# A change to a kernel

A Trainium2 kernel in raw Bass. Each change is traced through the code before it is run; then its result is given, and at the end why.

## The inputs

From the reference program:

~~~python
kernel_name = 'mk_seq_preln_d1_jaxref_r8_8e1583'
~~~

The reference program's inputs, by name, type and shape:

~~~text
L0_attn_x: float32 [16, 256, 128]
L0_attn_Wq: float32 [128, 128]
L0_attn_bq: float32 [128]
L0_attn_Wk: float32 [128, 128]
L0_attn_bk: float32 [128]
L0_attn_Wv: float32 [128, 128]
L0_attn_bv: float32 [128]
L0_attn_Wo: float32 [128, 128]
L0_attn_bo: float32 [128]
L0_ffn_Wg: float32 [128, 8]
L0_ffn_Ws1: float32 [128, 256]
L0_ffn_Ws3: float32 [128, 256]
L0_ffn_Ws2: float32 [256, 128]
L0_ffn_We1: float32 [8, 128, 256]
L0_ffn_We3: float32 [8, 128, 256]
L0_ffn_We2: float32 [8, 256, 128]
~~~

## The kernel

This version passes the check below. Parts that the changes do not touch are left out, as marked.

~~~python
from contextlib import ExitStack
import concourse.bass as bass
from concourse import mybir
ALU = mybir.AluOpType
ACT = mybir.ActivationFunctionType
AX = mybir.AxisListType
F32 = mybir.dt.float32
F32R = mybir.dt.float32r
P = 128
NB = 16
S = 256
D = 128
H = 16
DH = 8
G = 4
J = 4
TT = S // P
NT = NB * TT
F = 256
FH = F // P
NE = 8
NEX = NE + 1
GB = (6, 6, 4)
NG = len(GB)
GT = tuple(b * TT for b in GB)
GT0 = tuple(sum(GT[:g]) for g in range(NG))
GTX = max(GT)
SLOTS = tuple(2 * t + NE - 1 for t in GT)
# ... lines 29 to 37 left out
CH = 512
NCH = NB * S // CH
CT = CH // P
KA = 96
KB = 104
NBUF = 3
SCALE = float(DH) ** -0.5
EPS = 1e-5
C_ROPE = 0
C_IDENT = C_ROPE + 2 * S
C_MASK = C_IDENT + P
C_BEFORE = C_MASK + J
C_ONES = C_BEFORE + P
C_FULL = C_ONES + P
# ... lines 52 to 58 stand in the diff
        def sem(name):
            return ctx.enter_context(nc.semaphore(name))
        X = sb("X", [P, NT, D])
# ... lines 62 to 82 stand in the diff
        late = sb("late", [P, 3 * S])
        HL = sb("HL", [P, 2, 2, S], F32R)
        QK = sb("QK", [P, NBUF, 2, G, S], F32R)
        KZ = sb("KZ", [P, NBUF, G, J, S], F32R)
        VX = sb("VX", [P, NBUF, TT, H, 32])
        MX = sb("MX", [P, TT, H])
        MHL = sb("MHL", [P, TT, G, 2, J], F32R)
        MT = sb("MT", [32, S], F32R)
        PR = sb("PR", [P, 8, TT, S])
        UT = sb("UT", [P, G, S])
        rden = sb("rden", [P, TT, H])
        XF = sb("XF", [P, NB * S])
        XN2 = sb("XN2", [P, NT, D])
        GE = sb("GE", [P, NT, NE])
        GW = sb("GW", [P, NT, 2])
# ... lines 98 to 102 left out
        xn2 = tok[:, 2 * P:4 * P].rearrange("p (a d) -> p a d", a=TT)
# ... lines 104 to 109 stand in the diff
        XT = tok[:, 0:3 * P].rearrange("p (n t) -> p n t", n=3)
        YS = late[:, :].rearrange("p (n a d) -> p n a d", n=2, a=TRI)
        vx_flat = VX[:, :, :, :, :].rearrange("p n a h c -> p (n a h c)")
        SIL = vx_flat[:, 0:2 * CH].rearrange("p (n t) -> p n t", n=2)
        HID = vx_flat[:, 2 * CH:6 * CH].rearrange("p (n q t) -> p n q t", n=2, q=FH)
        TSIL = vx_flat[:, 0:2 * F].rearrange("p (n f) -> p n f", n=2)
        THID = vx_flat[:, 2 * CH:2 * CH + 3 * F].rearrange("p (n f) -> p n f", n=3)
        WB = [vx_flat[:, at:at + 2 * F] for at in (2 * CH + 3 * F, 2 * CH + 5 * F, 2 * F)]
        NY = NT // 2
        Y = PR[:, :, :, :].rearrange("p n a t -> p (n a t)").rearrange("p (t k d) -> p t k d", t=NY, k=2)
# ... lines 120 to 133 left out
        ps = ctx.enter_context(nc.psum_tensor("ps", [P, 8, 512], F32))
        SA, SB, PU, PM = 0, 2, 5, 6
# ... lines 136 to 138 left out
        ld = sem("ld")
        wld = sem("wld")
# ... lines 141 to 147 stand in the diff
        xn2_ok = sem("xn2_ok")
        xt_ok = sem("xt_ok")
        xnT_ok = sem("xnT_ok")
        q_ok = sem("q_ok"); k_ok = sem("k_ok"); v_ok = sem("v_ok")
# ... lines 152 to 157 stand in the diff
        sa_ok = sem("sa_ok")
        mx_ok = sem("mx_ok")
        mh_ok = sem("mh_ok"); ml_ok = sem("ml_ok")
        mt_ok = sem("mt_ok")
        mts_ok = sem("mts_ok")
        sh_ok = [sem(f"sh_ok{g}") for g in range(G)]
        sb_ok = sem("sb_ok")
        ex_ok = sem("ex_ok")
        pv_ok = sem("pv_ok")
        ut_ok = sem("ut_ok")
        un_ok = sem("un_ok")
        rd_ok = sem("rd_ok")
        att_ok = sem("att_ok")
# ... lines 171 to 178 left out
        zero_st = sem("zero_st")
        rt = sem("rt")
        sel_ok = sem("sel_ok"); rm_ok = sem("rm_ok"); rv_ok = sem("rv_ok")
# ... lines 182 to 194 left out
        UP, TX, TD, RM = 0, (3, 6), 4, 7
        NUP, NTD = 3, 2
        SG, SU, SY = 0, 2, 4
        rope = cst[:, C_ROPE:C_ROPE + 2 * S].rearrange("p (a t) -> p a t", a=2)
        ident = cst[:, C_IDENT:C_IDENT + P]
        def mask(j):
            return cst[:, C_MASK + j:C_MASK + j + 1]
        before = cst[:, C_BEFORE:C_BEFORE + P]
        ones = cst[:, C_ONES:C_ONES + P]
        later = cst[:, C_LATER:C_LATER + NE].rearrange("p (o e) -> p o e", o=1)
        xs_v = [a.rearrange("(j p) d -> p j d", p=P) for a in xs]
        ys_v = [a.rearrange("(j p) d -> p j d", p=P) for a in ys]
# ... lines 207 to 219 stand in the diff
            return (0 <= i + 2 < NB, 0 <= i + 1 < NB, 0 <= i < NB, 0 <= i - 1 < NB, 0 <= i - 2 < NB)
# ... lines 221 to 232 left out
        def _(sp):
            def load_tokens(n):
                lo, hi = XLOADS[n:n + 2]
                sp.dma_start(X[:, lo:hi, :], x_v[:, lo:hi, :]).then_inc(xld[n], 16)
            load_tokens(0)
            sp.dma_start(cst[:, :], const).then_inc(cst_ld, 16)
            sp.dma_start(wraw[:, 0:4, :], w_att[:, 0:4 * D].rearrange("p (n d) -> p n d", n=4)).then_inc(wqk_ld, 16)
# ... lines 240 to 247 stand in the diff
                front, _, scores, _, _ = has
                if scores:
                    sp.wait_ge(mts_ok, i + 1)
                    for g in range(G):
                        sp.dma_start(QK[KA:KB, ph, 0, g, :].bitcast(F32), MT[8 * g:8 * g + 8, :].bitcast(F32)).then_inc(sh_ok[g], 16)
                if front:
                    f, pf = i + 2, (ph + 2) % NBUF
                    flat = HL[:, :, :, :].rearrange("p a b t -> p (a b) t")
                    def stack(g, r):
                        q, k = ((0, 2), (1, 2), (0, 3))[r]
                        sp.dma_start(QK[32 * r:32 * r + 32, pf, :, g, :].bitcast(F32),
                                     flat[32 * g:32 * g + 32, q:k + 1:k - q, :].bitcast(F32)).then_inc(qk_ok[g], 16)
# ... lines 260 to 300 left out
            def store(c):
                if SH1 <= c < EARLY:
                    sp.wait_ge(yr_ok, c + 1)
                else:
                    sp.wait_ge(cb_ok, 2 * c + 2)
                sp.dma_start(out_v[:, c * CT:(c + 1) * CT, :], X[:, c * CT:(c + 1) * CT, :]).then_inc(out_ok, 16)
            for c in range(NCH):
                store(c)
            sp.wait_ge(out_ok, 16 * NCH)
        @block.gpsimd
        def _(pool):
# ... lines 312 to 327 stand in the diff
                pool.indirect_dma_start(
                    out=xs[g][:, :], in_=XN2[:, t, :], in_offset=None,
                    out_offset=bass.IndirectOffsetOnAxis(ap=SLOT[:, t, k:k + 1].bitcast(mybir.dt.uint32), axis=0),
# ... lines 331 to 337 stand in the diff
                if t >= NY and k == 0 and t % CT == 0:
                    pool.wait_ge(cb_ok, 2 * ((t - NY) // CT) + 2)
                pool.indirect_dma_start(
                    out=Y[:, t % NY, k, :], out_offset=None, in_=ys[g][:, :],
                    in_offset=bass.IndirectOffsetOnAxis(ap=SLOT[:, t, k:k + 1].bitcast(mybir.dt.uint32), axis=0),
# ... lines 343 to 352 stand in the diff
                pool.tensor_tensor(rc[:, :, :], rc[:, :, :], rs[:, :, :], op=ALU.add).then_inc(rot_ok, 1)
            def low_part(f):
                pool.wait_ge(hi_ok, f + 1)
                pool.tensor_tensor(HL[:, :, 1, :], rc[:, :, :], HL[:, :, 0, :].bitcast(F32),
                                   op=ALU.subtract).then_inc(lo_ok, 1)
            def pad_keys(f, pf, g):
# ... lines 359 to 361 left out
                for j in range(1, J):
                    last = pool.tensor_scalar(KZ[:, pf, g, j, :], QK[:, pf, 1, g, :].bitcast(F32),
                                              mask(j), 1.0, ALU.mult, ALU.mult)
                last.then_inc(kz_ok, 1)
            def keep_tokens(t):
                pool.wait_ge(xf_ok, t + 1)
                pool.tensor_copy(XF[:, bass.ds(t * S, S)], xf)
                pool.tensor_copy(XN2[:, tiles(t), :], xn2).then_inc(keep_ok, 1)
            def iteration(i, ph, has, _):
                front, _, _, _, gates = has
                dyn = not isinstance(i, int)
# ... lines 373 to 379 stand in the diff
                if not dyn and i == -2:
                    pool.wait_ge(xn_ok, 1)
                    first_root(1)
                f, pf = i + 2, (ph + 2) % NBUF
# ... lines 384 to 412 stand in the diff
                for n in range(2 * GT[g]):
                    scatter(g, n)
            pool.wait_ge(pv_ok, NB * G)
# ... lines 416 to 422 left out
        def _(act):
            def norm_apply(b, src, dst, r, n, ready, done):
                act.wait_ge(ready, b + 1)
                for a in range(TT):
                    last = act.activation(dst[:, a, :], src[:, a, :], ACT.Identity, bias=n[:, a:a + 1],
                                          scale=r[:, a:a + 1])
                last.then_inc(done, 1)
# ... lines 430 to 436 left out
            def iteration(i, ph, has, _):
# ... lines 438 to 458 left out
                def hi_part():
                    f = i + 2
                    act.wait_ge(rot_ok, f + 1)
                    if not isinstance(i, int) or f >= 1:
                        for g in range(G):
                            act.wait_ge(qk_ok[g], 16 * STACKS * f)
# ... lines 465 to 474 stand in the diff
                    act.activation(GE[:, tiles(t), :], ps[:, PM, 0:TT * NE].rearrange("p (a e) -> p a e", a=TT),
                                   ACT.Exp, scale=-1.0).then_inc(ge_ok, 1)
                def att_evac():
                    t = i - 1
                    act.wait_ge(at_ok, t + 1)
                    act.activation(attT[:, :], ps[:, PM + 1, 0:S], ACT.Copy).then_inc(atT_ok, 1)
                def first_apply():
                    act.wait_ge(xt_ok, i + 3)
# ... lines 483 to 492 stand in the diff
                for slot in range(H):
                    if slot < J:
                        if tail:
                            exp_head(i - 1, (ph - 1) % NBUF, H - J + slot)
                    elif scores:
# ... lines 498 to 507 stand in the diff
                        first_apply()
                    if slot == 11 and tail:
# ... lines 510 to 540 left out
            def rows_out(i):
# ... lines 542 to 544 left out
                act.wait_ge(td_ok, i + 1)
# ... lines 546 to 552 stand in the diff
            for i in range(NTILES):
# ... lines 554 to 561 left out
                shared(c)
# ... lines 563 to 588 stand in the diff
                ins.then_inc(rt, 1)
                dve.wait_ge(rt, steps[0])
            def route_top(g):
                n, rows = GT[g], slice(GT0[g], GT0[g] + GT[g])
                (gate, hot_0, hot_1, sel, _), (_, scan_b) = route_buffers(g)
                dve.wait_ge(ge_ok, sum(GB[:g + 1]))
# ... lines 595 to 607 left out
            def route_weights(g):
                n, rows = GT[g], slice(GT0[g], GT0[g] + GT[g])
                _, (_, scan_b) = route_buffers(g)
                both = scan_b.rearrange("p t e -> p (t e)")[:, 0:n].rearrange("p (t o) -> p t o", o=1)
                step(dve.tensor_tensor(both[:, :, 0], GW[:, rows, 0], GW[:, rows, 1], op=ALU.add))
                step(dve.reciprocal(both[:, :, 0], both[:, :, 0]))
                step(dve.scalar_tensor_tensor(GW[:, rows, :], GW[:, rows, :], 1.0 / 3.0, both.broadcast_to([P, n, 2]),
                                              op0=ALU.mult, op1=ALU.mult))
# ... lines 616 to 636 left out
            def route_starts(g):
                n = GT[g]
                scan_a, scan_b, tiles_a, tiles_b, _ = slot_buffers(g)
                filled = wide(g)[:, 0:NE * n].rearrange("p (e k) -> p e k", e=NE)
                full = cst[:, C_FULL:C_FULL + n].rearrange("p (o k) -> p o k", o=1)
                lead = NE // 2
                dve.memset(tiles_a[:, 0:lead], 0.0)
                dve.memset(tiles_b[:, 0:lead], 0.0)
                count = scan_a[:, LEAD + n - 1, :].rearrange("p (e o) -> p e o", o=1)
                step(dve.tensor_tensor(filled, count.broadcast_to([P, NE, n]), full.broadcast_to([P, NE, n]), op=ALU.is_gt))
                step(dve.tensor_reduce(tiles_a[:, lead:], filled, op=ALU.add, axis=AX.X))
                for k, (a, b) in enumerate(((tiles_a, tiles_b), (tiles_b, tiles_a), (tiles_a, tiles_b))):
                    step(dve.tensor_tensor(b[:, lead:], a[:, lead:], a[:, lead - (1 << k):lead + NE - (1 << k)], op=ALU.add))
            def route_slots(g):
                n, rows = GT[g], slice(GT0[g], GT0[g] + GT[g])
                (gate, hot_0, hot_1, _, pos), _ = route_buffers(g)
                scan_a, scan_b, _, tiles_b, spot = slot_buffers(g)
                lead = NE // 2
                first = tiles_b[:, lead - 1:lead + NE - 1].rearrange("p (o e) -> p o e", o=1)
                step(dve.scalar_tensor_tensor(scan_b[:, LEAD:, :], first.broadcast_to([P, n, NE]), float(P),
                                              scan_a[:, LEAD - 1:LEAD + n - 1, :], op0=ALU.mult, op1=ALU.add))
                step(dve.tensor_tensor(pos, pos, scan_b[:, LEAD:, :], op=ALU.add))
                for k, hot in enumerate((hot_0, hot_1)):
                    step(dve.tensor_tensor(gate, hot, pos, op=ALU.mult))
                    step(dve.tensor_reduce(spot[:, :, k], gate, op=ALU.add, axis=AX.X))
                dve.tensor_copy(SLOT[:, rows, :], spot).then_inc(slot_ok, 1)
            def route_owners(g):
                slots = SLOTS[g]
                _, _, _, tiles_b, _ = slot_buffers(g)
                placed = wide(g)[0:1, 0:slots * NE].rearrange("p (j e) -> p j e", j=slots)
                owner = wide(g)[0:1, 576:576 + slots]
                slot_no = cst[0:1, C_SLOT:C_SLOT + slots].rearrange("p (j o) -> p j o", o=1)
                end = tiles_b[0:1, NE // 2:].rearrange("p (o e) -> p o e", o=1)
                step(dve.tensor_tensor(placed, slot_no.broadcast_to([1, slots, NE]), end.broadcast_to([1, slots, NE]),
                                       op=ALU.is_ge))
                step(dve.tensor_reduce(owner, placed, op=ALU.add, axis=AX.X))
                dve.tensor_scalar(EID[:, SLOT0[g]:SLOT0[g] + slots], owner, float(NE - 1), None, ALU.min).then_inc(eid_ok, 1)
            def iteration(i, ph, has, lowest):
                front, maxima, scores, tail, gates = has
                more = not isinstance(i, int) or i + 4 < NB
                def reduce(u):
                    if not maxima:
                        return
                    a = i + 1
                    if u == 0 and (not isinstance(i, int) or a >= 1):
                        dve.wait_ge(ml_ok, a)
                    dve.wait_ge(sa_ok, a * H + u + 1)
                    hp, qt = u // 2, u % 2
                    dve.tensor_reduce(MX[:, qt, 2 * hp:2 * hp + 2],
                                      ps[:, SA + u % 2, :].rearrange("p (h k) -> p h k", h=2),
                                      op=ALU.max, axis=AX.X).then_inc(mx_ok, 1)
                def rope_mul(n, wait, bank_, done):
# ... lines 689 to 692 left out
                    dve.scalar_tensor_tensor(rc[:, n, :], ps[:, PM + bank_, 0:S], bcol[:, 2 * n:2 * n + 1],
# ... lines 694 to 731 stand in the diff
                    dve.wait_ge(wo_ok, t + 1)
                    dve.wait_ge(bo_ok, t + 1)
                    dve.tensor_tensor(X[:, tiles(t), :], ps[:, PM, 0:S].rearrange("p (a d) -> p a d", a=TT),
                                      X[:, tiles(t), :], op=ALU.add).then_inc(x2_ok, 1)
                def split_maxima():
# ... lines 737 to 739 left out
                    if maxima:
                        dve.wait_ge(mx_ok, a * H + H)
                        if not isinstance(i, int) or a >= 1:
                            dve.wait_ge(mt_ok, a)
# ... lines 744 to 754 stand in the diff
                if isinstance(i, int) and i == -2:
                    statistics(1)
                    means(1)
# ... lines 758 to 764 stand in the diff
                    if not isinstance(i, int) or i >= 3:
# ... lines 766 to 777 stand in the diff
                reduce(4)
# ... lines 779 to 795 stand in the diff
                reduce(13)
                if more:
                    means(i + 4)
                if tail:
                    residual()
                reduce(14)
# ... lines 802 to 813 stand in the diff
                    n = c * FH + q
# ... lines 815 to 861 left out
            for c in range(2, SH1):
                residual(c - 2)
# ... lines 864 to 870 stand in the diff
                if i + 2 < NTILES:
# ... lines 872 to 892 left out
        def _(pe):
# ... lines 894 to 910 left out
            def count_routes(g, bank_):
                n = GT[g] * NE
                flat = route_buffers(g)[0][3].rearrange("p t e -> p (t e)")
                mm(ps[:, bank_, 0:n], before, flat, start=True, stop=True)
                mm(ps[:, bank_, n:2 * n], ones, flat, start=True, stop=True).then_inc(rm_ok, 1)
            def iteration(i, ph, has, _):
                front, maxima, scores, tail, gates = has
                dyn = not isinstance(i, int)
                f, t, gt = i + 2, i - 1, i - 2
                pa = (ph + 1) % NBUF
                def unit(u):
                    if not maxima:
                        return
                    a = i + 1
                    if u % G == 0:
                        pe.wait_ge(kz_ok, a * G + u // G + 1)
                    n = a * H + u
                    if dyn or n >= 2:
                        pe.wait_ge(mx_ok, n - 1)
                    hp, qt = u // 2, u % 2
                    g, j = hp // 2, 2 * (hp % 2)
                    mm(ps[:, SA + u % 2, :], QK[0:KA, pa, 0, g, qt * P:(qt + 1) * P],
                       KZ[0:KA, pa, g, j:j + 2, :], start=True, stop=True).then_inc(sa_ok, 1)
                def head(slot):
# ... lines 935 to 953 left out
                def back_to_rows(a, bank_):
                    for g in range(G):
                        last = pe.transpose(ps[:, PM + bank_, g * P:(g + 1) * P], UT[:, g, a * P:(a + 1) * P], ident)
                    last.then_inc(un_ok, 1)
# ... lines 958 to 971 left out
                def front_tokens():
# ... lines 973 to 981 left out
                    for a in range(TT):
                        last = pe.transpose(ps[:, PM + 1, a * P:(a + 1) * P], xn[:, a, :], ident)
                    last.then_inc(xt_ok, 1)
                def queries():
# ... lines 986 to 990 left out
                    if scores:
# ... lines 992 to 997 stand in the diff
                        project(1, 1, k_ok)
                def values():
                    if not front:
                        return
                    if isinstance(i, int) and i == -2:
                        pe.wait_ge(ld, 16 * NLD)
                    pe.wait_ge(rq_ok, f + 1)
                    for a in range(TT):
# ... lines 1006 to 1011 stand in the diff
                    pe.wait_ge(ut_ok, t * 2 + 2)
                    if front:
# ... lines 1014 to 1020 stand in the diff
                    if front:
                        pe.wait_ge(vx_ok, f + 1)
                    elif scores:
# ... lines 1024 to 1034 stand in the diff
                def output():
# ... lines 1036 to 1043 stand in the diff
                    last.then_inc(wo_ok, 1)
                def second_tokens():
                    if not gates:
                        return
                    pe.wait_ge(xn2_ok, gt + 1)
                    if tail:
# ... lines 1050 to 1057 stand in the diff
                        return
                    pe.wait_ge(xf_ok, gt + 1)
                    if tail:
# ... lines 1061 to 1068 stand in the diff
                    if g >= 2 and tail:
                        heads_out(t, (ph - 1) % NBUF, g)
# ... lines 1071 to 1079 stand in the diff
                if scores:
# ... lines 1081 to 1093 left out
                unit(7); heads(3); head(7)
# ... lines 1095 to 1103 stand in the diff
                unit(15); heads(1); head(15); gate_logits()
            run(pe, iteration)
            pe.wait_ge(ex_ok, NB * H)
# ... lines 1107 to 1113 stand in the diff
                        pe.wait_ge(tm_ok, NTILES)
# ... lines 1115 to 1145 left out
            def tile_up(i):
# ... lines 1147 to 1150 left out
                for q in range(2 * FH):
                    last = mm(ps[:, UP + i % NUP, q * P:(q + 1) * P], WB[i % 3][:, q * P:(q + 1) * P], XT[:, i % 3, :],
                              start=True, stop=True)
                last.then_inc(tu_ok, 1)
            def tile_down(i, e):
# ... lines 1156 to 1160 left out
                for v in range(FH):
# ... lines 1162 to 1167 stand in the diff
                shared_up(c)
                shared_down(c - 1)
                if c == 1:
                    pe.wait_ge(sel_ok, NG)
# ... lines 1172 to 1211 left out
def kernel(L0_attn_x, L0_attn_Wq, L0_attn_bq, L0_attn_Wk, L0_attn_bk, L0_attn_Wv, L0_attn_bv, L0_attn_Wo, L0_attn_bo,
# ... lines 1213 to 1216 left out
    def swapped(a):
        a = np.asarray(a)
# ... lines 1219 to 1225 stand in the diff
    w_up = np.concatenate([w1, w3], axis=2).transpose(1, 0, 2)
# ... lines 1227 to 1233 stand in the diff
        args.append(nc.dram_tensor(f"in_{name}", a.shape, mybir.dt.from_np(a.dtype), kind="ExternalInput").ap())
# ... lines 1235 to 1240 left out
~~~

## The check

Each version is built for the chip and then run in the instruction-level simulator with its race detector on. The run must end, and the outputs must be finite and agree with the reference within bounds. A version can fail by a data race, a semaphore race, a deadlock, NaN or inf, wrong values, a read of memory that it has not written, or a refusal by the build. The simulator fills memory that was never written with NaN and refuses most reads of bytes that still belong to an earlier tile. The race detector takes semaphore waits and drains, with what follows from them, as order. Queue order serves between TensorE's matmuls and transposes, except in the row-tile case below; on another engine it does not order a compute instruction's write after an earlier compute instruction's read, whatever the distance. It also counts as data races, when nothing orders them, two engines on one PSUM bank and 32-partition quadrant, reads included; two matmuls from different row tiles of one tiling mode into one bank and quadrant; and two Pool instructions in which different Q7 cores both read or both write the same 16 partitions, the cores being counted from each operand's start partition. A wait on an engine's compute instruction covers its earlier compute instructions. Most reads of SBUF or PSUM bytes last written under another tensor's name are refused, padding included.

## Change 1, to the kernel above

~~~diff
--- before.py
+++ after.py
@@ -52,7 +52,7 @@
 C_SLOT = C_FULL + GTX
 C_LATER = C_SLOT + SLX
 C_ALL = C_LATER + NE
-def layer_kernel(nc, x, w_att, b_cols, bv, bo, Wg, w_up, w_down, const, out, xs, ys):
+def layer_kernel(nc, x, w_att, b_cols, bo, Wg, w_up, w_down, const, out, xs, ys):
     with ExitStack() as ctx:
         def sb(name, shape, dt=F32):
             return ctx.enter_context(nc.sbuf_tensor(name, shape, dt))
@@ -62,21 +62,19 @@
         cst = sb("cst", [P, C_ALL])
         wraw = sb("wraw", [P, 6, D])
         wg = sb("wg", [P, NE])
-        bcol = sb("bcol", [P, 4])
-        brow = sb("brow", [P, 2, D])
+        bcol = sb("bcol", [P, 5])
+        brow = sb("brow", [P, D])
         stat = sb("stat", [P, TT, 6])
         mv = sb("mv", [P, TT, 2])
-        veps = sb("veps", [P, TT])
         rstd = sb("rstd", [P, TT])
-        nmean = sb("nmean", [P, TT])
         nbias = sb("nbias", [P, TT])
-        nmean2 = sb("nmean2", [P, TT])
         nbias2 = sb("nbias2", [P, TT])
         halves = sb("halves", [P, TT])
+        epsilon = sb("epsilon", [P, TT])
+        minus = sb("minus", [P, TT])
         silu_table = sb("silu_table", [P, 1])
         stat2 = sb("stat2", [P, TT, 6])
         mv2 = sb("mv2", [P, TT, 2])
-        veps2 = sb("veps2", [P, TT])
         rstd2 = sb("rstd2", [P, TT])
         tok = sb("tok", [P, 7 * P])
         rcs = sb("rcs", [P, 2, 2, S])
@@ -104,6 +102,7 @@
         xf = tok[:, 4 * P:6 * P]
         rc, rs = rcs[:, 0, :, :], rcs[:, 1, :, :]
         att = late[:, 0:S].rearrange("p (a d) -> p a d", a=TT)
+        bv_wide = late[:, 0:P]
         attT, xnT = late[:, S:2 * S], late[:, 2 * S:3 * S]
         XS = HL[:, :, :, :].rearrange("p a b t -> p (a b t)")[:, 0:2 * TRI * D].bitcast(F32).rearrange(
             "p (n a d) -> p n a d", n=2, a=TRI)
@@ -141,7 +140,7 @@
         xld = [sem(f"xld{n}") for n in range(4)]
         setup_dve = sem("setup_dve")
         setup_pool = sem("setup_pool")
-        ve1 = sem("ve1"); ve2 = sem("ve2"); st1 = sem("st1"); mv1 = sem("mv1"); rs1 = sem("rs1")
+        st1 = sem("st1"); mv1 = sem("mv1"); rs1 = sem("rs1")
         rr1 = sem("rr1"); rr2 = sem("rr2")
         st2 = sem("st2"); mvs2 = sem("mvs2"); rs2 = sem("rs2")
         xn_ok = sem("xn_ok")
@@ -152,6 +151,7 @@
         rq_ok = sem("rq_ok"); rk_ok = sem("rk_ok")
         vx_ok = sem("vx_ok")
         bo_ok = sem("bo_ok")
+        bv_ok = sem("bv_ok"); bw_ok = sem("bw_ok"); bb_ok = sem("bb_ok")
         rot_ok = sem("rot_ok"); hi_ok = sem("hi_ok"); lo_ok = sem("lo_ok")
         qk_ok = [sem(f"qk_ok{g}") for g in range(G)]
         kz_ok = sem("kz_ok")
@@ -207,13 +207,15 @@
         x_v = x.rearrange("b (a p) d -> p (b a) d", p=P)
         out_v = out.rearrange("b (a p) d -> p (b a) d", p=P)
         XLOADS = (0, 2, 4, 16, NT)
-        NLD = 4
+        NLD = 3
         STACKS = 3
-        ZEROS = XF[:, NB * S // 2:NB * S]
+        ZEROS = XF[:, NB * S * 3 // 4:NB * S]
         xz_v = [a.rearrange("(p j) d -> p (j d)", p=P) for a in xs]
-        ZERO_PARTS = [(g, SLOTS[g] * n // m, SLOTS[g] * (n + 1) // m) for g, m in ((0, 3), (1, 3), (2, 2)) for n in range(m)]
-        ZERO_AT = {1: ZERO_PARTS[0:2], 2: ZERO_PARTS[2:4], 9: ZERO_PARTS[4:6], 10: ZERO_PARTS[6:8]}
+        ZERO_PARTS = [(g, SLOTS[g] * n // m, SLOTS[g] * (n + 1) // m) for g, m in ((0, 4), (1, 4), (2, 3)) for n in range(m)]
+        ZERO_AT = {1: ZERO_PARTS[0:3], 2: ZERO_PARTS[3:6], 9: ZERO_PARTS[6:9], 10: ZERO_PARTS[9:11]}
         ROUTE_AT = {NB - 2: 0, NB - 1: 1}
+        KEPT = NBUF * 3 - 2
+        ROUTE_BANK = (PM, SA)
         def tiles(b):
             return bass.ds(b * TT, TT)
         def stages(i):
@@ -240,8 +242,7 @@
             sp.dma_start(bcol[:, :], b_cols).then_inc(bcol_ld, 16)
             load_tokens(1)
             sp.dma_start(wraw[:, 4:6, :], w_att[:, 4 * D:6 * D].rearrange("p (n d) -> p n d", n=2)).then_inc(ld, 16)
-            for n, b in enumerate((bv, bo)):
-                sp.dma_start(brow[:, n, :], b.rearrange("(o d) -> o d", o=1).broadcast_to([P, D])).then_inc(ld, 16)
+            sp.dma_start(brow[:, :], bo.rearrange("(o d) -> o d", o=1).broadcast_to([P, D])).then_inc(ld, 16)
             sp.dma_start(wg[:, :], Wg).then_inc(ld, 16)
             load_tokens(2)
             def iteration(i, ph, has, _):
@@ -312,16 +313,19 @@
             pool.memset(VX[:, :, :, :, :], 0.0).then_inc(setup_pool, 1)
             pool.wait_ge(setup_pool, 1)
             pool.memset(VX[:, :, :, :, DH:DH + 1], 1.0).then_inc(setup_pool, 1)
-            pool.wait_ge(setup_dve, 1)
-            def root(b, v, m, r, n, ready, half, done):
+            pool.wait_ge(setup_dve, 3)
+            def root(b, m, r, n, ready, half, done):
                 pool.wait_ge(ready, b + 1)
-                pool.tensor_tensor(r[:, :], v[:, :], halves[:, :], op=ALU.pow).then_inc(half, 1)
-                pool.wait_ge(half, b + 1)
-                pool.tensor_tensor(n[:, :], m[:, :], r[:, :], op=ALU.mult).then_inc(done, 1)
+                pool.tensor_tensor(r[:, :], m[:, :, 1:2].rearrange("p a o -> p (a o)"), epsilon[:, :], op=ALU.add).then_inc(half, 1)
+                pool.tensor_tensor(n[:, :], m[:, :, 0:1].rearrange("p a o -> p (a o)"), minus[:, :], op=ALU.mult).then_inc(half, 1)
+                pool.wait_ge(half, 3 * b + 2)
+                pool.tensor_tensor(r[:, :], r[:, :], halves[:, :], op=ALU.pow).then_inc(half, 1)
+                pool.wait_ge(half, 3 * b + 3)
+                pool.tensor_tensor(n[:, :], n[:, :], r[:, :], op=ALU.mult).then_inc(done, 1)
             def first_root(b):
-                root(b, veps, nmean, rstd, nbias, ve1, rr1, rs1)
+                root(b, mv, rstd, nbias, mv1, rr1, rs1)
             first_root(0)
-            pool.wait_ge(setup_dve, NBUF + 1)
+            pool.wait_ge(setup_dve, NBUF + 3)
             pool.wait_ge(cst_ld, 16)
             def scatter(g, n):
                 t, k = GT0[g] + n // 2, n % 2
@@ -331,7 +335,8 @@
                 ).then_inc(sc_st[g], 16)
             def scatter_ready(g):
                 pool.wait_ge(slot_ok, g + 1)
-                pool.wait_ge(keep_ok, sum(GB[:g + 1]))
+                pool.wait_ge(keep_ok, min(KEPT, sum(GB[:g + 1])))
+                pool.wait_ge(xn2_ok, sum(GB[:g + 1]))
                 pool.wait_ge(zero_st, 16 * len(ZERO_PARTS))
             def gather(g, n):
                 t, k = GT0[g] + n // 2, n % 2
@@ -343,10 +348,10 @@
                 ).then_inc(y_ld[t // CT], 16)
             def add_bias(f):
                 if isinstance(f, int) and f == 0:
-                    pool.wait_ge(ld, 16 * NLD)
+                    pool.wait_ge(bb_ok, 1)
                 pool.wait_ge(xn_ok, f + 1)
                 pool.tensor_tensor(X[:, tiles(f), :], X[:, tiles(f), :],
-                                   brow[:, 1:2, :].broadcast_to([P, TT, D]), op=ALU.add).then_inc(bo_ok, 1)
+                                   brow[:, :].rearrange("p (o d) -> p o d", o=1).broadcast_to([P, TT, D]), op=ALU.add).then_inc(bo_ok, 1)
             def rotate(f):
                 pool.wait_ge(rk_ok, f + 1)
                 pool.wait_ge(rq_ok, f + 1)
@@ -373,7 +378,7 @@
                 if gates:
                     if dyn or i >= 3:
                         pool.wait_ge(xn2_ok, i - 2)
-                    root(i - 2, veps2, nmean2, rstd2, nbias2, ve2, rr2, rs2)
+                    root(i - 2, mv2, rstd2, nbias2, mvs2, rr2, rs2)
                 if dyn or -1 <= i < NB - 3:
                     pool.wait_ge(xn_ok, i + 3)
                     first_root(i + 3)
@@ -384,29 +389,28 @@
                 if front and (dyn or i != -1):
                     rotate(f)
                     low_part(f)
-                if front:
+                if front and (dyn or i != -2):
                     add_bias(f)
                 if not dyn and i == -2:
                     rotate(1)
-                if not dyn and i - 3 == NB // 2:
-                    pool.wait_ge(zero_st, 16 * len(ZERO_PARTS))
-                if dyn or i >= 3:
+                if dyn or 3 <= i < KEPT + 3:
                     keep_tokens(i - 3)
                 if not dyn and NB - 1 <= i <= NB:
                     if i == NB - 1:
                         scatter_ready(0)
-                    for n in range(8) if i == NB - 1 else range(8, 13):
+                    for n in range(8) if i == NB - 1 else range(8, 12):
                         scatter(0, n)
                 if front:
                     for g in range(G):
                         pad_keys(f, pf, g)
                         if not dyn and i == -2 and g == 1:
                             low_part(1)
+                if not dyn and i == -2:
+                    add_bias(f)
                 if not dyn and i == 0:
                     pool.memset(ZEROS, 0.0).then_inc(zeros_ok, 1)
             run(pool, iteration)
-            keep_tokens(NB - 1)
-            for n in range(13, 2 * GT[0]):
+            for n in range(12, 2 * GT[0]):
                 scatter(0, n)
             for g in range(1, NG):
                 scatter_ready(g)
@@ -465,10 +469,22 @@
                     act.activation(HL[:, :, 0, :], rc[:, :, :], ACT.Copy).then_inc(hi_ok, 1)
                 def second_norm():
                     t = i - 2
+                    kept = isinstance(i, int) and t >= KEPT
                     act.wait_ge(xt2_ok, t + 1)
-                    if not isinstance(i, int) or t >= 1:
+                    if kept and t == NB * 3 // 4:
+                        act.wait_ge(zero_st, 16 * len(ZERO_PARTS))
+                    if not kept and (not isinstance(i, int) or t >= 1):
                         act.wait_ge(keep_ok, t)
-                    act.activation(xf, ps[:, PM + 1, 0:S], ACT.Copy).then_inc(xf_ok, 1)
+                    act.activation(XF[:, t * S:(t + 1) * S] if kept else xf, ps[:, PM + 1, 0:S], ACT.Copy).then_inc(xf_ok, 1)
+                def values_evac():
+                    f, pf = i + 2, (ph + 2) % NBUF
+                    if isinstance(i, int) and f == 0:
+                        act.wait_ge(setup_pool, 2)
+                    act.wait_ge(v_ok, f + 1)
+                    if not isinstance(i, int) or i >= 1:
+                        act.wait_ge(pv_ok, i * G)
+                    act.activation(VX[:, pf, :, :, 0:DH], ps[:, PM, 0:S].rearrange("p (a h d) -> p a h d", a=TT, h=H),
+                                   ACT.Copy).then_inc(vx_ok, 1)
                 def gate_exp():
                     t = i - 2
                     act.wait_ge(g_ok, t + 1)
@@ -483,10 +499,11 @@
                     norm_apply(i + 3, X[:, tiles(i + 3), :], xn, rstd, nbias, rs1, xn_ok)
                 def second_apply():
                     t = i - 2
-                    if not isinstance(i, int) or t >= 1:
+                    kept = isinstance(i, int) and t >= KEPT
+                    if not kept and (not isinstance(i, int) or t >= 1):
                         act.wait_ge(xt2_ok, t)
                         act.wait_ge(keep_ok, t)
-                    norm_apply(t, X[:, tiles(t), :], xn2, rstd2, nbias2, rs2, xn2_ok)
+                    norm_apply(t, X[:, tiles(t), :], XN2[:, tiles(t), :] if kept else xn2, rstd2, nbias2, rs2, xn2_ok)
                 more = front and (not isinstance(i, int) or i + 3 < NB)
                 if isinstance(i, int) and i == -2:
                     first_apply()
@@ -498,10 +515,14 @@
                         exp_head(i, ph, slot - J)
                     if slot == 0 and scores:
                         maxima_evac()
+                    if slot == 5 and front and not tail:
+                        values_evac()
                     if slot == 5 and front:
                         hi_part()
                     if slot == 6 and tail:
                         evac_heads(i - 1, 1)
+                    if slot == 6 and front and tail:
+                        values_evac()
                     if slot == 8 and gates:
                         second_apply()
                     if slot == 9 and more and (not isinstance(i, int) or i != -2):
@@ -546,7 +567,7 @@
                 act.activation(YS[:, k % 2, m, :], ps[:, TD + i % NTD, 0:D], ACT.Copy).then_inc(tde_ok, 1)
             for c in range(SH1):
                 shared(c)
-            act.wait_ge(keep_ok, NB)
+            act.wait_ge(keep_ok, KEPT)
             act.wait_ge(su_ok, SH1 * FH)
             tokens_T(0)
             tokens_T(1)
@@ -563,26 +584,25 @@
         @block.vector
         def _(dve):
             dve.memset(halves[:, :], -0.5).then_inc(setup_dve, 1)
+            dve.memset(epsilon[:, :], EPS).then_inc(setup_dve, 1)
+            dve.memset(minus[:, :], -1.0).then_inc(setup_dve, 1)
             def norm_stats(src, st, s_st):
                 for a in range(TT):
                     last = dve.bn_stats(st[:, a, :], src[:, a, :])
                 last.then_inc(s_st, 1)
-            def norm_mean(b, st, m, v, n, s_mv, done):
+            def norm_mean(st, m, s_mv):
                 for a in range(TT):
                     last = dve.bn_aggr(m[:, a, :], st[:, a, :])
                 last.then_inc(s_mv, 1)
-                dve.wait_ge(s_mv, b + 1)
-                dve.tensor_scalar(v[:, :], m[:, :, 1:2].rearrange("p a o -> p (a o)"), EPS, None, ALU.add)
-                dve.tensor_scalar(n[:, :], m[:, :, 0:1].rearrange("p a o -> p (a o)"), -1.0, None,
-                                  ALU.mult).then_inc(done, 1)
             dve.wait_ge(xld[0], 16)
             norm_stats(X[:, tiles(0), :], stat, st1)
             dve.wait_ge(st1, 1)
-            norm_mean(0, stat, mv, veps, nmean, mv1, ve1)
+            norm_mean(stat, mv, mv1)
             for n in range(NBUF):
                 dve.memset(QK[KA:P, n, 1, :, :].bitcast(F32), 1.0).then_inc(setup_dve, 1)
             dve.wait_ge(cst_ld, 16)
             dve.wait_ge(bcol_ld, 16)
+            dve.tensor_scalar(bv_wide, ones, bcol[:, 4:5], None, ALU.mult).then_inc(bv_ok, 1)
             steps = [0]
             def step(ins):
                 steps[0] += 1
@@ -694,38 +714,31 @@
                                              rope[:, 0, :], op0=ALU.add, op1=ALU.mult)
                     dve.scalar_tensor_tensor(rs[:, n, :], ps[:, PM + bank_, S:2 * S], bcol[:, 2 * n + 1:2 * n + 2],
                                              rope[:, 1, :], op0=ALU.add, op1=ALU.mult).then_inc(done, 1)
-                def values():
-                    f, pf = i + 2, (ph + 2) % NBUF
-                    if isinstance(i, int) and f == 0:
-                        dve.wait_ge(ld, 16 * NLD)
-                        dve.wait_ge(setup_pool, 2)
-                    dve.wait_ge(v_ok, f + 1)
-                    if not isinstance(i, int) or i >= 1:
-                        dve.wait_ge(pv_ok, i * G)
-                    dve.tensor_tensor(VX[:, pf, :, :, 0:DH],
-                                      ps[:, PM, 0:S].rearrange("p (a h d) -> p a h d", a=TT, h=H),
-                                      brow[:, 0:1, :].rearrange("p o (h d) -> p o h d", h=H)
-                                      .broadcast_to([P, TT, H, DH]), op=ALU.add).then_inc(vx_ok, 1)
+                def output_bias():
+                    dve.wait_ge(bw_ok, 1)
+                    dve.wait_ge(ld, 16 * NLD)
+                    dve.tensor_tensor(brow[:, :], ps[:, PM, S:S + D], brow[:, :], op=ALU.add).then_inc(bb_ok, 1)
                 def statistics(b):
                     if isinstance(i, int) and i < 0:
                         for n in range(1 if b == 1 else b, 2 if b == 1 else b + 1):
                             dve.wait_ge(xld[n], 16)
+                    dve.wait_ge(mv1, b)
                     norm_stats(X[:, tiles(b), :], stat, st1)
                     dve.wait_ge(st1, b + 1)
                     dve.wait_ge(rs1, b)
                 def means(b):
-                    norm_mean(b, stat, mv, veps, nmean, mv1, ve1)
-                def normalise(a):
+                    norm_mean(stat, mv, mv1)
+                def normalise():
                     t = i - 1
-                    bk_ = PM + 1 - a
-                    u = ps[:, bk_, :].rearrange("p (h c) -> p h c", h=H)
-                    dve.wait_ge(un_ok, t * TT + a + 1)
-                    dve.reciprocal(rden[:, a, :], u[:, :, DH:DH + 1].rearrange("p h o -> p (h o)")).then_inc(rd_ok, 1)
-                    dve.wait_ge(rd_ok, t * TT + a + 1)
-                    if a == 0 and (not isinstance(i, int) or t >= 1):
+                    u = ps[:, PM:PM + 2, :].rearrange("p a (h c) -> p (a h) c", h=H)
+                    r = rden[:, :, :].rearrange("p a h -> p (a h)")
+                    dve.wait_ge(un_ok, t * TT + TT)
+                    dve.reciprocal(r, u[:, :, DH:DH + 1].rearrange("p h o -> p (h o)")).then_inc(rd_ok, 1)
+                    dve.wait_ge(rd_ok, t + 1)
+                    if not isinstance(i, int) or t >= 1:
                         dve.wait_ge(at_ok, t)
-                    dve.tensor_tensor(att[:, a, :].rearrange("p (h d) -> p h d", h=H), u[:, :, 0:DH],
-                                      rden[:, a, :].rearrange("p (h o) -> p h o", o=1).broadcast_to([P, H, DH]),
+                    dve.tensor_tensor(att.rearrange("p a (h d) -> p (a h) d", h=H), u[:, :, 0:DH],
+                                      r.rearrange("p (h o) -> p h o", o=1).broadcast_to([P, TT * H, DH]),
                                       op=ALU.mult).then_inc(att_ok, 1)
                 def residual():
                     t = i - 1
@@ -744,11 +757,10 @@
                         m = MX[:, :, :].rearrange("p a (g j) -> p a g j", g=G)
                         dve.tensor_scalar(MHL[:, :, :, 0, :], m, -1.0, None, ALU.mult).then_inc(mh_ok, 1)
                         dve.wait_ge(mh_ok, a + 1)
-                        for qt in range(TT):
-                            last = dve.scalar_tensor_tensor(
-                                MHL[:, qt, :, 1, :], m[:, qt, :, :], -1.0, MHL[:, qt, :, 0, :].bitcast(F32),
-                                op0=ALU.mult, op1=ALU.subtract)
-                        last.then_inc(ml_ok, 1)
+                        hl = MHL[:, :, :, :, :].rearrange("p a g l j -> p (a g) l j")
+                        dve.scalar_tensor_tensor(hl[:, :, 1, :], MX[:, :, :].rearrange("p a (g j) -> p (a g) j", g=G), -1.0,
+                                                 hl[:, :, 0, :].bitcast(F32), op0=ALU.mult,
+                                                 op1=ALU.subtract).then_inc(ml_ok, 1)
                 if scores:
                     reduce(0)
                 front_first = front and not scores
@@ -758,7 +770,8 @@
                 if front_first:
                     rope_mul(0, q_ok, 0, rq_ok)
                     rope_mul(1, k_ok, 1, rk_ok)
-                    values()
+                    if i == -2:
+                        output_bias()
                     reduce(0)
                 if gates:
                     dve.wait_ge(st2, i - 1)
@@ -766,12 +779,20 @@
                         dve.wait_ge(rs2, i - 2)
                 reduce(1)
                 if gates:
-                    norm_mean(i - 2, stat2, mv2, veps2, nmean2, mvs2, ve2)
-                if isinstance(i, int) and i in ROUTE_AT:
+                    norm_mean(stat2, mv2, mvs2)
+                routing = ROUTE_AT[i] if isinstance(i, int) and i in ROUTE_AT else None
+                if routing == 0:
                     dve.wait_ge(lo_ok, NB)
                     dve.wait_ge(hi_ok, NB)
-                    route_top(ROUTE_AT[i])
-                    route_weights(ROUTE_AT[i])
+                if routing is not None:
+                    route_top(routing)
+                if routing == 0:
+                    route_weights(routing)
+                if isinstance(i, int) and i == NB:
+                    dve.wait_ge(pv_ok, (NB - 2) * G)
+                    route_starts(1)
+                    route_slots(1)
+                    route_owners(1)
                 reduce(2); reduce(3)
                 if front and not front_first:
                     rope_mul(0, q_ok, 0, rq_ok)
@@ -779,17 +800,14 @@
                 if front and not front_first:
                     rope_mul(1, k_ok, 1, rk_ok)
                 reduce(5); reduce(6); reduce(7)
-                if front and not front_first:
-                    values()
                 reduce(8); reduce(9)
+                reduce(10); reduce(11)
                 if tail:
-                    normalise(0)
-                reduce(10)
-                if tail:
-                    normalise(1)
-                reduce(11)
-                if isinstance(i, int) and i in ROUTE_AT:
-                    route_counts(ROUTE_AT[i], PM)
+                    normalise()
+                if routing == 1:
+                    route_weights(routing)
+                if routing is not None:
+                    route_counts(routing, ROUTE_BANK[routing])
                 reduce(12)
                 if more:
                     statistics(i + 4)
@@ -802,12 +820,14 @@
                 reduce(15)
                 split_maxima()
                 if tail:
+                    if not isinstance(i, int) or i >= 2:
+                        dve.wait_ge(mvs2, i - 1)
                     norm_stats(X[:, tiles(i - 1), :], stat2, st2)
-                if isinstance(i, int) and i in ROUTE_AT:
+                if routing == 0:
                     dve.wait_ge(pv_ok, (NB - 2) * G)
-                    route_starts(ROUTE_AT[i])
-                    route_slots(ROUTE_AT[i])
-                    route_owners(ROUTE_AT[i])
+                    route_starts(0)
+                    route_slots(0)
+                    route_owners(0)
             run(dve, iteration)
             def shared(c):
                 for q in range(FH):
@@ -864,7 +884,7 @@
                 shared(c)
             residual(SH1 - 2)
             residual(SH1 - 1)
-            dve.wait_ge(keep_ok, NB)
+            dve.wait_ge(keep_ok, KEPT)
             weights(0)
             weights(1)
             for i in range(NTILES):
@@ -992,6 +1012,7 @@
                         pe.wait_ge(mts_ok, i + 1)
                     elif i == -1:
                         pe.wait_ge(vx_ok, f)
+                        pe.wait_ge(bb_ok, 1)
                     project(0, 0, q_ok)
                 def keys():
                     if front:
@@ -1006,6 +1027,9 @@
                         last = mm(ps[:, PM, a * P:(a + 1) * P], xnT[:, a * P:(a + 1) * P], wraw[:, 4, :],
                                   start=True, stop=True)
                     last.then_inc(v_ok, 1)
+                    if isinstance(i, int) and i == -2:
+                        pe.wait_ge(bv_ok, 1)
+                        mm(ps[:, PM, S:S + D], bv_wide, wraw[:, 5, :], start=True, stop=True).then_inc(bw_ok, 1)
                 def rows_0():
                     if not tail:
                         return
@@ -1014,7 +1038,7 @@
                         pe.wait_ge(rk_ok, f + 1)
                     else:
                         pe.wait_ge(xf_ok, gt)
-                    back_to_rows(0, 1)
+                    back_to_rows(1, 1)
                 def rows_1():
                     if not tail:
                         return
@@ -1024,11 +1048,11 @@
                         pe.wait_ge(mts_ok, i + 1)
                     else:
                         pe.wait_ge(ge_ok, gt)
-                    back_to_rows(1, 0)
+                    back_to_rows(0, 0)
                 def attention_T():
                     if not tail:
                         return
-                    pe.wait_ge(att_ok, t * TT + TT)
+                    pe.wait_ge(att_ok, t + 1)
                     for a in range(TT):
                         last = pe.transpose(ps[:, PM + 1, a * P:(a + 1) * P], att[:, a, :], ident)
                     last.then_inc(at_ok, 1)
@@ -1036,8 +1060,8 @@
                     if not tail:
                         return
                     pe.wait_ge(atT_ok, t + 1)
-                    if not dyn and i in ROUTE_AT:
-                        pe.wait_ge(rv_ok, ROUTE_AT[i] + 1)
+                    if not dyn and i in ROUTE_AT and ROUTE_AT[i] == 0:
+                        pe.wait_ge(rv_ok, 1)
                     for a in range(TT):
                         last = mm(ps[:, PM, a * P:(a + 1) * P], attT[:, a * P:(a + 1) * P], wraw[:, 5, :],
                                   start=True, stop=True)
@@ -1050,8 +1074,10 @@
                         pe.wait_ge(atT_ok, t + 1)
                     else:
                         pe.wait_ge(xf_ok, gt)
+                    kept = not dyn and gt >= KEPT
                     for a in range(TT):
-                        last = pe.transpose(ps[:, PM + 1, a * P:(a + 1) * P], xn2[:, a, :], ident)
+                        last = pe.transpose(ps[:, PM + 1, a * P:(a + 1) * P], XN2[:, gt * TT + a, :] if kept else xn2[:, a, :],
+                                            ident)
                     last.then_inc(xt2_ok, 1)
                 def gate_logits():
                     if not gates:
@@ -1061,8 +1087,9 @@
                         pe.wait_ge(x2_ok, t + 1)
                     else:
                         pe.wait_ge(ge_ok, gt)
+                    rows = XF[:, gt * S:(gt + 1) * S] if not dyn and gt >= KEPT else xf
                     for a in range(TT):
-                        last = mm(ps[:, PM, a * NE:(a + 1) * NE], xf[:, a * P:(a + 1) * P], wg[:, :],
+                        last = mm(ps[:, PM, a * NE:(a + 1) * NE], rows[:, a * P:(a + 1) * P], wg[:, :],
                                   start=True, stop=True)
                     last.then_inc(g_ok, 1)
                 def heads(g):
@@ -1071,9 +1098,11 @@
                     elif g < 2 and scores:
                         heads_out(i, ph, g)
                 def routing_rows():
-                    pe.wait_ge(sel_ok, ROUTE_AT[i] + 1)
-                    pe.wait_ge(att_ok, t * TT + TT)
-                    count_routes(ROUTE_AT[i], PM)
+                    g = ROUTE_AT[i]
+                    pe.wait_ge(sel_ok, g + 1)
+                    if g == 0:
+                        pe.wait_ge(att_ok, t + 1)
+                    count_routes(g, ROUTE_BANK[g])
                 if not scores:
                     front_tokens(); queries(); keys(); values()
                 unit(0); head(0)
@@ -1095,9 +1124,9 @@
                 unit(8); head(8)
                 unit(9); head(9); rows_0()
                 unit(10); head(10); rows_1()
+                unit(11); heads(0); head(11)
                 if not dyn and i in ROUTE_AT:
                     routing_rows()
-                unit(11); heads(0); head(11)
                 unit(12); attention_T(); head(12)
                 unit(13); head(13); output(); second_tokens()
                 unit(14); head(14)
@@ -1107,7 +1136,8 @@
             pe.wait_ge(ut_ok, NB * 2)
             pe.wait_ge(wld, 16 * 2 * NEX)
             def shared_up(c):
-                pe.wait_ge(keep_ok, (c + 1) * CH // S)
+                pe.wait_ge(keep_ok, min(KEPT, (c + 1) * CH // S))
+                pe.wait_ge(xf_ok, (c + 1) * CH // S)
                 for q in range(FH):
                     n = c * FH + q
                     if c == SH1:
@@ -1162,6 +1192,7 @@
                     last = mm(ps[:, TD + i % NTD, 0:D], THID[:, i % 3, v * P:(v + 1) * P],
                               dn_flat[:, bass.ds((e + 1) * (FH * D) + v * D, D)], start=v == 0, stop=v == FH - 1)
                 last.then_inc(td_ok, 1)
+            pe.wait_ge(rv_ok, 2)
             shared_up(0)
             pe.wait_ge(ge_ok, NB)
             for c in range(1, SH1):
@@ -1219,7 +1250,8 @@
         return a.reshape(a.shape[:-1] + (a.shape[-1] // 2, 2))[..., ::-1].reshape(a.shape)
     w_att = np.concatenate([np.asarray(L0_attn_Wq), swapped(L0_attn_Wq), np.asarray(L0_attn_Wk),
                             swapped(L0_attn_Wk), np.asarray(L0_attn_Wv), np.asarray(L0_attn_Wo)], axis=1)
-    b_cols = np.stack([np.asarray(L0_attn_bq), swapped(L0_attn_bq), np.asarray(L0_attn_bk), swapped(L0_attn_bk)], axis=1)
+    b_cols = np.stack([np.asarray(L0_attn_bq), swapped(L0_attn_bq), np.asarray(L0_attn_bk), swapped(L0_attn_bk),
+                       np.asarray(L0_attn_bv)], axis=1)
     w1 = np.concatenate([np.asarray(L0_ffn_Ws1)[None], np.asarray(L0_ffn_We1)])
     w3 = np.concatenate([np.asarray(L0_ffn_Ws3)[None], np.asarray(L0_ffn_We3)])
     w2 = np.concatenate([np.asarray(L0_ffn_Ws2)[None], np.asarray(L0_ffn_We2)])
@@ -1227,7 +1259,7 @@
     w_down = w2.reshape(NEX, FH, P, D).transpose(2, 0, 1, 3)
     nc = bacc.Bacc("TRN2", target_bir_lowering=False, num_devices=1)
     arrays, args = {}, []
-    for name, a in (("x", L0_attn_x), ("w_att", w_att), ("b_cols", b_cols), ("bv", L0_attn_bv), ("bo", L0_attn_bo),
+    for name, a in (("x", L0_attn_x), ("w_att", w_att), ("b_cols", b_cols), ("bo", L0_attn_bo),
                     ("Wg", L0_ffn_Wg), ("w_up", w_up), ("w_down", w_down), ("const", constants())):
         a = np.ascontiguousarray(a)
         arrays[f"in_{name}"] = a
~~~

### Trace

1. The diff, in its order.
- Signature and SBUF: `bv` goes. `bcol` becomes 5 wide and `brow` [P, D]. `veps`, `nmean`, `veps2` and `nmean2` go. `epsilon` and `minus` arrive, and `bv_wide = late[:, 0:P]` aliases `att`.
- Semaphores: `ve1`, `ve2` out; `bv_ok`, `bw_ok`, `bb_ok` in.
- Constants: `NLD` 3, `ZEROS` the last quarter of `XF`, 11 zero parts, `KEPT` = 7, `ROUTE_BANK` = (PM, SA).
- SP: one `brow` load.
- Pool: `root` makes the epsilon sum and the negation, `add_bias` waits `bb_ok`, `keep_tokens` stops at t = 6, scatter counts change.
- ACT: `values_evac` (bank PM to `VX`); for t >= 7 the second norm writes `XN2` and `XF` directly.
- DVE: setup memsets, `bv_wide`, `output_bias`, one `normalise` over two banks, routing moved.
- PE: a matmul into `ps[:, PM, S:S+D]`, swapped bank numbers, new `wait_ge` counts.
- Host: `bv` becomes column 5 of `b_cols`.

2. Load counts. `ld` is incremented by the `wraw[:, 4:6]` load, the `brow` load and the `wg` load: 3 × 16 = 48 = 16 * NLD. `values` waits for it at i = -2, and `output_bias` waits for it before touching `brow`. Closed.

3. `setup_dve`. There are now three memsets before the NBUF ones. Pool waits 3, then NBUF + 3 = 6. The increments all come from DVE, in order. `halves`, `epsilon` and `minus` are covered by the first wait. Closed.

4. `root`. For b = 0, `half` goes to 1 and 2 after the two independent operations. The wait 3*0+2 passes, pow makes 3, and the wait 3 passes. For b = 1 the counts are 5 and 6. The inputs `mv` were written before `mv1` reached b + 1. DVE's rewriting of `mv` is held by `dve.wait_ge(rs1, b)` in `statistics`, after the last Pool reader. For the second norm `dve.wait_ge(rs2, i - 2)` stands before `norm_mean`. Dropping the old `s_mv` wait is sound because its consumers on DVE moved away, and the `stat` rewrite gained `wait_ge(mv1, b)`. Closed.

5. `bv_wide`. Is it overwritten by `att`? DVE writes it once after `cst_ld` and `bcol_ld`. PE waits `bv_ok` and reads it at i = -2. The first `att` write is at i = 1, after `un_ok` from PE, which follows that matmul. Each column m of the stationary holds bv, giving bv @ Wo on every row, which is the right fold since attention weights sum to one. Values closed.

6. Bank PM at i = -2. The PE lines are:
`last.then_inc(v_ok, 1)`
then `pe.wait_ge(bv_ok, 1)`
then `mm(ps[:, PM, S:S + D], bv_wide, wraw[:, 5, :], ...).then_inc(bw_ok, 1)`.
So `v_ok` = 1 is posted before the matmul that writes columns 256 to 383 of the same bank PM, on all 128 partitions. The v results sit in columns 0 to 255 of that bank. Data survives, since the flag clears bits only and both groups are single matmuls.

Who reads those columns, and when? At i = -2, f = 0, `values_evac` on ACT runs at slot 5 (`front and not tail`). It waits `setup_pool` 2 and `v_ok` 1. The `pv_ok` wait is skipped because i < 1. It then issues `act.activation(VX[...], ps[:, PM, 0:S]...)`.

Does anything put the bias matmul before this read? `v_ok` = 1 covers PE instructions up to the last value matmul, none later. `setup_pool` is from the initial memsets. `bw_ok` and `bb_ok` are new names, and the printed hunks have ACT wait on neither; lines left out are unchanged and cannot name them.

Does anything put the read before the matmul? PE waits only `bv_ok` between them, a DVE setup increment. `vx_ok` is waited on by PE at i = -1, which is later.

7. Could an earlier ACT wait at i = -2 come from something behind that matmul? `scores`, `tail`, `maxima` and `gates` are all false (stages of i = -2 leave `front` alone). So `exp_head`, `maxima_evac`, `evac_heads` and `second_apply` do not run before slot 5. `first_apply` waits `xt_ok` 1 and `rs1`, both of which come before the values. With no maxima, PE's `unit` returns at once. Lines 438 to 458 are left out, and they predate these semaphores. After the bias matmul PE's next printed front signal belongs to i = -1, which itself waits `vx_ok` 1 from this very read. Hence no order exists in either direction.

The Trainium skill's PSUM page says that two engines on one bank and quadrant collide even when their columns are disjoint, so the column split does not save it. The matmul also follows immediately on PE, so real overlap is likely as well.

8. A second pair in the same place. DVE `output_bias` waits `bw_ok` 1 and `ld`, then reads `ps[:, PM, S:S + D]`. ACT reads `ps[:, PM, 0:S]`. Two engines read one bank, and neither waits for the other: ACT has no wait on `bb_ok`, and DVE has none on `vx_ok`. Before the change both accesses would have been DVE's own, since `values()` was there. Moving the evacuation to ACT removed that cover. This is a second unordered bank access.

9. Does i = -2 deadlock first? PE: queries, keys, values (`rq_ok` 1 from DVE), bias matmul. DVE: both rope steps, then `output_bias`, `bb_ok` 1. Pool's `add_bias(0)` now comes after the key padding. `rotate(1)` ahead of it needs PE's i = -1 queries, which wait `bb_ok` and `vx_ok` 1; both come without Pool's `add_bias`. No cycle.

10. Remaining places, briefly. `normalise` uses banks PM and PM+1 with a = 0 in PM (`back_to_rows(0, 0)`) and a = 1 in PM+1; `un_ok` reaches 2t+2 first. `att_ok` is now one per trip and PE waits t + 1. Group 1's counts go to bank SA at i = 15, where no unit runs and `sel_ok` follows all of DVE's reduces; `rv_ok` 2 guards the reuse. `ZEROS` starts at column 3072 = 12 × 256, and `act.wait_ge(zero_st, ...)` stands at t = 12. The range of the dynamic loop in `run` is left out, so its match with `KEPT` cannot be confirmed.

11. Weighing. The unordered bank PM accesses of steps 6 and 8 occur in the first iteration, on every schedule, before anything else doubtful. Values would stay finite and no wait is starved. The forecast is a data race on PSUM bank PM between PE's bias matmul (and DVE's read of it) and ACT's value evacuation at i = -2.

Verdict before the run: it fails with a data race (chance of passing: 7 in 100).

### Result

The version failed with a data race.

~~~text
PsumBankConflict: PSUM bank conflict (core 0): Activation READ(ps) and the earlier PE WRITE(ps) both use PSUM bank 6, partitions 0-31, and nothing orders them: the earlier instruction is PE instruction #9 and engine Activation is only synchronized with PE instructions through #8.
Prior Instruction I-7057 :  PE Matmult wait:S[bv_ok]>=1 out=[dt.float32@ps_set+3328:[[4096, 128], [1, 128]]] in=[dt.float32@wraw_set+640:[[768, 128], [1, 128]], dt.float32@late_set:[[768, 128], [1, 128]]] start_tensor_calc=True stop_tensor_calc=True tile_size=(128, 128) tile_position=(0, 0)  update:S[bw_ok]++1
Current Instruction I-1669 : ACT Activation wait:S[v_ok]>=1 out=[dt.float32@VX_set:[[3072, 128], [32, 32], [1, 8]]] in=[dt.float32@ps_set+3072:[[4096, 128], [1, 256]], 0, 1, 0] func=ActivationFunctionType.Copy  update:S[vx_ok]++1
~~~

## Trying a fix

Steps 6 and 8 found this. I-7057 is the bias matmul, PE #9 on bank 6; I-1669 is the `values_evac` read, and its `v_ok` reaches only #8. An ACT wait on `bb_ok` 1 at `f == 0` orders both the matmul and DVE's `output_bias` read before it.

~~~diff
--- before.py
+++ after.py
@@ -481,4 +481,5 @@
                     if isinstance(i, int) and f == 0:
                         act.wait_ge(setup_pool, 2)
+                        act.wait_ge(bb_ok, 1)
                     act.wait_ge(v_ok, f + 1)
                     if not isinstance(i, int) or i >= 1:
~~~

`bb_ok` comes from the DVE read, which waits `bw_ok` from the matmul, so one wait closes both bank pairs. Neither instruction needs `vx_ok`; PE first waits for that at i = -1, so no cycle appears. Later evacuations reach PE through `vx_ok` in `rows_1` or, likely, through `hi_part` and `kz_ok`. What remains is a hidden fault in the moved routing, the `KEPT` split against the left-out loop range, or buffer aliases. Chance of passing: 75 in 100.

The patched version passed the check.

The run confirms that one ACT wait on `bb_ok` clears the reported conflict and brings out no other fault; it was not run on a chip. The patch cures the fault, bank and columns kept. It gives up the overlap of the first value evacuation with the bias matmul and DVE's add. The wait on `bb_ok` in `queries` is now redundant: `vx_ok` 1 implies it. That `kz_ok` covers later evacuations is a guess at left-out lines.

## Why change 1 failed

The rule, given by the message and by the Trainium skill's PSUM page, is that two engines on one bank and quadrant need order, whichever columns they use. Before the change there was no bias matmul and no `output_bias` read, so after the last value matmul nothing unordered touched that bank.

The fault is one that a chip can meet: the skill page gives PSUM_COLLISION and mostly wrong data for colliding reads. Whether the two accesses overlap in time on a chip was not measured.

The trace in hindsight. The forecast was right, by the right cause. Step 6 decided it.

Step 7 is false at "PE's next printed front signal belongs to i = -1, which itself waits `vx_ok` 1": by the printed lines, `front_tokens()` posts `xt_ok` 2 before `queries()` makes that wait; lines 973 to 981 of it are left out. Its finding stands, since ACT's `first_apply` at i = -2 asks only `xt_ok` 1.

Step 8 is false at "Before the change both accesses would have been DVE's own": `output_bias` and its PSUM read did not exist then. Nor would leaving `values()` on DVE ahead of `output_bias` have ordered its read against the bias matmul, since `v_ok` is posted before that matmul. Its second fault is real by the code but is not in the message; in the patched version the `bb_ok` wait orders that pair too.

Recounts agree: 48, 6, 5 and 6, 3072. Step 7 leaned on left-out lines 438 to 458, and step 10 left `run` open; the message settles the missing order on ACT.

To carry over. When a matmul is put after the increment that releases a PSUM evacuation, or an evacuation moves to another engine, check every pair of engines on that bank and quadrant, reads included. Each pair needs an order in one direction, or different banks or quadrants, whatever the columns.
